# A change to a kernel

A Trainium2 kernel in raw Bass for eight cores. Each change is traced through the code before it is run; then its result is given, and at the end why.

## The inputs

From the reference program:

~~~python
kernel_name = 'mk_recurrent_d1_jaxref_2048_f595e0'
def setup_inputs(seed: int = 0):
    np.random.seed(seed)
    _w = jnp.asarray
    def _L0_attn_setup():
        import jax, jax.numpy as jnp
        import numpy as np
        D_MODEL = 2048
        SSM_RANK = 8
        FFN_RANK = D_MODEL // 64
        EPS = 1e-05
        def _layernorm(x, gamma, beta):
            mu = jnp.mean(x, axis=-1, keepdims=True)
            var = jnp.var(x, axis=-1, keepdims=True)
            return (x - mu) * jax.lax.rsqrt(var + EPS) * gamma + beta
        def _ssm_scan(u, decay):
            a = jnp.broadcast_to(decay, u.shape)
            def combine(e1, e2):
                a1, b1 = e1
                a2, b2 = e2
                return (a1 * a2, a2 * b1 + b2)
            _, h = jax.lax.associative_scan(combine, (a, u), axis=1)
            return h
        key = jax.random.key(seed)
        ks = jax.random.split(key, 10)
        d, r, rf = (D_MODEL, SSM_RANK, FFN_RANK)
        sc = 0.01
        return {'x': jax.random.normal(ks[0], (4, 4096, d), dtype=jnp.float32), 'ln_gamma': jnp.ones((d,), jnp.float32), 'ln_beta': jnp.zeros((d,), jnp.float32), 'W_in': jax.random.normal(ks[1], (d, r), jnp.float32) * (1.0 / np.sqrt(d)), 'b_in': jnp.zeros((r,), jnp.float32), 'decay_logit': jax.random.normal(ks[2], (r,), jnp.float32), 'W_out': jax.random.normal(ks[3], (r, d), jnp.float32) * (1.0 / np.sqrt(r)), 'b_out': jnp.zeros((d,), jnp.float32), 'D_skip': jax.random.normal(ks[4], (d,), jnp.float32) * 0.1, 'W_down': jax.random.normal(ks[5], (d, rf), jnp.float32) * sc, 'b_down': jnp.zeros((rf,), jnp.float32), 'W_up': jax.random.normal(ks[6], (rf, d), jnp.float32) * sc, 'b_up': jnp.zeros((d,), jnp.float32)}
    _L0_attn_in = _L0_attn_setup()
    def _L0_ffn_setup():
        import jax, jax.numpy as jnp
        import numpy as np
        LHS_BITS = 8
        RHS_BITS = 8
        def fake_quant(x, bits, axes):
            qmax = 2.0 ** (bits - 1) - 1.0
            amax = jnp.max(jnp.abs(x), axis=axes, keepdims=True)
            scale = jnp.where(amax > 0, amax / qmax, jnp.ones_like(amax))
            q = jnp.clip(jnp.round(x / scale), -qmax, qmax) * scale
            return x + jax.lax.stop_gradient(q - x)
        key = jax.random.key(seed)
        k1, k2, k3 = jax.random.split(key, 3)
        B, S, D, F = (4, 2048, 2048, 2048)
        x = jax.random.normal(k1, (B, S, D), dtype=jnp.float32)
        kernel = jax.random.normal(k2, (D, F), dtype=jnp.float32) * (1.0 / np.sqrt(D))
        bias = jax.random.normal(k3, (F,), dtype=jnp.float32) * 0.02
        return {'x': x, 'kernel': kernel, 'bias': bias}
    _L0_ffn_in = _L0_ffn_setup()
    _d = {
        "L0_attn_x": _L0_attn_in["x"],
        "L0_attn_ln_gamma": _L0_attn_in["ln_gamma"],
        "L0_attn_ln_beta": _L0_attn_in["ln_beta"],
        "L0_attn_W_in": _L0_attn_in["W_in"],
        "L0_attn_b_in": _L0_attn_in["b_in"],
        "L0_attn_decay_logit": _L0_attn_in["decay_logit"],
        "L0_attn_W_out": _L0_attn_in["W_out"],
        "L0_attn_b_out": _L0_attn_in["b_out"],
        "L0_attn_D_skip": _L0_attn_in["D_skip"],
        "L0_attn_W_down": _L0_attn_in["W_down"],
        "L0_attn_b_down": _L0_attn_in["b_down"],
        "L0_attn_W_up": _L0_attn_in["W_up"],
        "L0_attn_b_up": _L0_attn_in["b_up"],
        "L0_ffn_kernel": _L0_ffn_in["kernel"],
        "L0_ffn_bias": _L0_ffn_in["bias"],
    }
    _x0 = _d["L0_attn_x"]
    _d["L0_attn_x"] = jax.random.normal(jax.random.fold_in(jax.random.key(seed), 1), (16, 2048, 2048), dtype=_x0.dtype)
    del _x0
    return _d
~~~

## The kernel

This version passes the check below.

~~~python
import numpy as np
import ml_dtypes
import concourse.bass as bass
import concourse.mybir as mybir
from concourse.bass_utils import run_bass_kernel_spmd
from contextlib import ExitStack
F32 = mybir.dt.float32
F16 = mybir.dt.float16
BF16 = mybir.dt.bfloat16
U8 = mybir.dt.uint8
I8 = mybir.dt.int8
OP = mybir.AluOpType
AF = mybir.ActivationFunctionType
AX = mybir.AxisListType.X
D = 2048
ND = 16
CH = 128
EPS = 1e-5
TINY = 1e-30
MAGIC = 1536.0
N_CORES = 8
NU = 73
class Queue:
    def __init__(self, sem, marks, every=True):
        self.sem, self.marks, self.every = sem, marks, every
        self.steps, self.count, self.dma_count = [], 0, {}
    def put(self, emit, *after, mark=None, prev=False):
        after = list(after)
        if prev:
            after.append((self.sem, self.count))
        up = None
        if self.every or mark is not None:
            self.count += 1
            up = (self.sem, 1)
            if mark is not None:
                assert mark not in self.marks, mark
                self.marks[mark] = (self.sem, self.count)
        self.steps.append((emit, after, up))
    def dma(self, emit, sem, *after, mark=None):
        self.dma_count[sem] = self.dma_count.get(sem, 0) + 16
        if mark is not None:
            self.marks[mark] = (sem, self.dma_count[sem])
        self.steps.append((emit, list(after), (sem, 16)))
    def run(self, eng):
        passed = {}
        for emit, after, up in self.steps:
            need = {}
            for a in after:
                if a is None:
                    continue
                sem, value = self.marks[a] if isinstance(a, str) else a
                if value > passed.get(sem, 0) and value > need.get(sem, 0):
                    need[sem] = value
            todo = list(need.items())
            for sem, value in todo[:-1]:
                eng.wait_ge(sem, value)
            inst = emit(eng)
            if todo:
                inst.wait_op(todo[-1][0], todo[-1][1], "sem-ge")
            if up is not None:
                inst.then_inc(up[0], up[1])
            passed.update(need)
def build_nc(n_seq, seq_len):
    NCH = n_seq * seq_len // CH
    nc = bass.Bass("TRN2", target_bir_lowering=False)
    def din(name, shape, dt=F32):
        return nc.dram_tensor(name, shape, dt, kind="ExternalInput").ap()
    dx = din("L0_attn_x", [n_seq, seq_len, D])
    dker = din("L0_ffn_kernelT", [D, D])
    dcst = din("c_small", [128, 1024])
    dbig = din("c_big", [128, 2560])
    dout = nc.dram_tensor("out", [n_seq, seq_len, D], F32, kind="ExternalOutput").ap()
    es = ExitStack()
    def sb(name, shape, dt):
        return es.enter_context(nc.sbuf_tensor(name, shape, dt))
    def ps(name, shape, dt):
        return es.enter_context(nc.psum_tensor(name, shape, dt))
    def semaphore(name):
        return es.enter_context(nc.semaphore(name))
    with es:
        kq = sb("kq", [128, ND * D], BF16)
        x_t = [sb(f"x{i}", [128, D], F32) for i in range(4)]
        xc_t = [sb(f"xc{i}", [128, D], F32) for i in range(2)]
        t1 = sb("t1", [128, D], F32)
        g_t = sb("g", [128, D], F32)
        sc_bc = sb("sc_bc", [128, D], F32)
        brow = sb("brow", [128, D], F32)
        ccol = sb("ccol", [128, 1], F32)
        q8 = sb("q8", [128, D], U8)
        bq = sb("bq", [128, ND], F32)
        junk = sb("junk", [128, D], BF16)
        zix = sb("zix", [128, 2 * D], BF16)
        z_t, ix16 = zix[:, 0:D], zix[:, D:2 * D].bitcast(F16)
        spare = sb("spare", [128, 2 * D], BF16)
        ixb, diag = spare[:, 0:D], spare[:, D:2 * D]
        zT2 = sb("zT2", [128, 2 * D], BF16)
        ixT2 = sb("ixT2", [128, 2 * D], BF16)
        zT = [zT2[:, 0:D], zT2[:, D:2 * D]]
        ixT = [ixT2[:, 0:D], ixT2[:, D:2 * D]]
        k16 = [junk[:].bitcast(F16), sb("k16", [128, D], F16)[:]]
        wcat = sb("wcat", [128, ND * 80], BF16)
        gext = sb("gext", [128, ND * 34], BF16)
        waT = sb("waT", [128, ND * 10], BF16)
        wout4 = sb("wout4", [128, 512], BF16)
        wup2 = sb("wup2", [128, 1024], BF16)
        bw = sb("bw", [128, ND * 40], F32)
        cst = sb("cst", [128, 1024], F32)
        eyef = cst[:, 0:128]
        wint, woT, wdnt = cst[:, 128:256], cst[:, 256:384], cst[:, 384:896]
        cols, bcol = cst[:, 896:960], cst[:, 960:976]
        b40, logit = cst[:, 976:1016], cst[:, 1016:1017]
        gd = sb("gd", [128, 3 * ND], F32)
        eye16 = sb("eye16", [128, 128], F16)
        eyeb = sb("eyeb", [128, 128], BF16)
        onesf = sb("onesf", [128, 128], F32)
        onesb = sb("onesb", [128, 128], BF16)
        wg = sb("wg", [9, 34], BF16)
        c40 = sb("c40", [128, 40], F32)
        dec = sb("dec", [128, 4], F32)
        decay = sb("decay", [128, CH], F32)
        kst = sb("kst", [128, 4 * ND], F32)
        bst = sb("bst", [128, 8], F32)
        bcq = sb("bcq", [128, ND], I8)
        bcf = sb("bcf", [128, ND], F32)
        c1536 = sb("c1536", [128, 1], F32)
        cneg = sb("cneg", [128, 1], F32)
        cm1536 = sb("cm1536", [128, 1], F32)
        cm1 = sb("cm1", [128, 1], F32)
        uS = sb("uS", [128, 128], F32)
        h_t = [sb(f"h{i}", [128, CH], F32) for i in range(4)]
        haug_t = [sb(f"haug{i}", [128, CH], BF16) for i in range(2)]
        a33 = sb("a33", [128, 34], F32)
        b33 = sb("b33", [128, 34], F32)
        gsum = sb("gsum", [128, 32], F32)
        bws = sb("bws", [128, 40], F32)
        hfS = sb("hfS", [128, 128], F32)
        hfaug = sb("hfaug", [128, CH], BF16)
        t24 = sb("t24", [128, 24], F32)
        st_t = [sb(f"st{i}", [128, 32], F32) for i in range(3)]
        ln_t = [sb(f"ln{i}", [128, 16], F32) for i in range(3)]
        kq3 = kq[:].rearrange("p (j f) -> p j f", f=D)
        wo_st, be_st = (ixT[1].bitcast(F32)[:, a:a + 512] for a in (0, 512))
        wu_st, sk_st = zT[1].bitcast(F32), q8[:].bitcast(F32)
        px = ps("px", [128, D], F32)
        py = [ps(f"py{i}", [128, 512], F32) for i in range(2)]
        pu = ps("pu", [128, 512], F32)
        pt = ps("pt", [128, 512], F32)
        kstage = [px[:].bitcast(F16)[:, 1024 * b:1024 * (b + 1)] for b in range(4)]
        slots = [x_t[2], x_t[3], g_t, t1, xc_t[1], x_t[1], spare, x_t[2], x_t[3], g_t, t1, xc_t[1], spare, x_t[2], x_t[3], g_t]
        kslot = [v[:] if v is not spare else v[:].bitcast(F32) for v in slots]
        marks = {}
        P = Queue(semaphore("s_pe"), marks, every=False)
        V = Queue(semaphore("s_dve"), marks)
        S = Queue(semaphore("s_act"), marks)
        G = Queue(semaphore("s_pool"), marks)
        Y = Queue(semaphore("s_sp"), marks, every=False)
        d_c = semaphore("d_const")
        d_b = semaphore("d_big")
        d_k = [semaphore(f"d_k{i}") for i in range(ND)]
        d_x = [semaphore(f"d_x{i}") for i in range(4)]
        d_o = [semaphore(f"d_o{i}") for i in range(4)]
        d_z = [semaphore(f"d_z{i}") for i in range(2)]
        d_i = [semaphore(f"d_i{i}") for i in range(2)]
        def load_k(n):
            prior = max((m for m in range(n) if slots[m] is slots[n]), default=None)
            Y.dma(lambda e: e.dma_start(out=kslot[n], in_=dker[128 * n:128 * (n + 1), :]), d_k[n],
                      None if prior is None else f"kq16_{prior}", mark=f"k{n}")
        gam, bet, skp, bou = (cols[:, ND * i:ND * (i + 1)] for i in range(4))
        win3 = wint.rearrange("p (j r) -> p j r", r=8)
        wdn3 = wdnt.rearrange("p (j r) -> p j r", r=32)
        woT3 = woT.rearrange("p (j r) -> p j r", r=8)
        wcat3 = wcat[:].rearrange("p (j r) -> p j r", r=80)
        gext3 = gext[:].rearrange("p (j r) -> p j r", r=34)
        waT3 = waT[:].rearrange("p (j r) -> p j r", r=10)
        bw3 = bw[:].rearrange("p (j r) -> p j r", r=40)
        diag3 = diag.rearrange("p (j r) -> p j r", r=128)
        uS4 = uS[:].rearrange("p (q r) -> p q r", r=32)
        hfS2 = hfS[:].rearrange("p (q r) -> p q r", r=64)
        gdc, c1c = (gd[:, ND * i:ND * (i + 1)] for i in range(2))
        def over(col, n):
            return col.unsqueeze(2).to_broadcast([128, ND, n])
        def g_fills():
            G.put(lambda e: e.memset(c1536[:], MAGIC), mark="c1536")
            G.put(lambda e: e.memset(cneg[:], -0.5), mark="cneg")
            G.put(lambda e: e.memset(cm1536[:], -MAGIC), mark="cm1536")
            G.put(lambda e: e.memset(cm1[:], -1.0))
            G.put(lambda e: e.memset(onesf[:], 1.0))
            G.put(lambda e: e.memset(onesb[:], 1.0))
            G.put(lambda e: e.memset(uS[:], 0.0))
            G.put(lambda e: e.memset(uS4[:, :, 8:9], 1.0), prev=True, mark="uS_fill")
            G.put(lambda e: e.memset(hfS[:], 0.0), mark="hfS_fill")
            G.put(lambda e: e.memset(a33[:], 0.0))
            G.put(lambda e: e.memset(gext[:], 1.0), mark="gext_fill")
        def g_eyes():
            G.put(lambda e: e.tensor_copy(eye16[:], eyef), "consts", mark="eye16")
            G.put(lambda e: e.tensor_copy(eyeb[:], eyef), mark="eyeb")
        def g_piece(name):
            if name == "gext":
                G.put(lambda e: e.tensor_tensor(gext3[:, :, 0:32], wdn3, over(gam, 32), OP.mult), "consts", prev=True,
                      mark="gext0")
            elif name == "bw":
                G.put(lambda e: e.tensor_tensor(bw3[:, :, 0:8], win3, over(bet, 8), OP.mult))
                G.put(lambda e: e.tensor_tensor(bw3[:, :, 8:40], wdn3, over(bet, 32), OP.mult), mark="bw")
            elif name == "gd":
                G.put(lambda e: e.tensor_tensor(gdc, gam, skp, OP.mult))
                G.put(lambda e: e.tensor_tensor(c1c, bet, skp, OP.mult))
                G.put(lambda e: e.tensor_tensor(c1c, c1c, bou, OP.add), prev=True)
                G.put(lambda e: e.tensor_copy(waT3[:, :, 0:8], woT3))
                G.put(lambda e: e.tensor_copy(waT3[:, :, 8:9], c1c.unsqueeze(2)), prev=True)
            elif name == "scaled":
                G.put(lambda e: e.tensor_tensor(wdn3, wdn3, over(gam, 32), OP.mult), prev=True)
            elif name == "centred":
                G.put(lambda e: e.tensor_tensor(wdn3, wdn3, gsum[:].unsqueeze(1).to_broadcast([128, ND, 32]), OP.subtract),
                      "gsum", prev=True)
            elif name == "copies":
                G.put(lambda e: e.tensor_copy(wcat3[:, :, 8:40], wdn3), prev=True)
                G.put(lambda e: e.tensor_copy(gext3[:, :, 0:32], wdn3), mark="folded")
            elif name == "wcat":
                G.put(lambda e: e.tensor_tensor(wcat3[:, :, 40:72], wdn3, over(gdc, 32), OP.mult), prev=True)
                G.put(lambda e: e.tensor_tensor(wcat3[:, :, 0:8], win3, over(gam, 8), OP.mult))
                G.put(lambda e: e.tensor_copy(wcat3[:, :, 72:73], gdc.unsqueeze(2)), mark="wcat")
            elif name == "fills":
                G.put(lambda e: e.memset(hfS2[:, :, 32:33], 1.0), "ccol_t", mark="fills")
            elif name == "wout":
                G.put(lambda e: e.tensor_tensor(be_st, be_st, sk_st, OP.mult), "big")
                G.put(lambda e: e.tensor_tensor(wout4[:], wo_st, be_st, OP.add), prev=True, mark="wout4")
            elif name == "wup":
                G.put(lambda e: e.tensor_copy(wup2[:], wu_st), "big", mark="wup2")
            else:
                j = int(name[4:])
                G.put(lambda e, j=j: e.tensor_tensor(diag3[:, j:j + 4, :], eyef.unsqueeze(1).to_broadcast([128, 4, 128]),
                                                     over(gdc, 128)[:, j:j + 4, :], OP.mult), "kq16_12", prev=True,
                      mark="diag" if j == 12 else None)
        def s_decay():
            S.put(lambda e: e.activation(dec[:, 1:2], logit, AF.Exp, bias=0.0, scale=-1.0), "consts", mark="dec_exp")
            S.put(lambda e: e.activation(dec[:, 0:1], logit, AF.Silu, bias=0.0, scale=1.0), "consts")
        def v_decay():
            V.put(lambda e: e.memset(decay[:], 1.0))
            V.put(lambda e: e.tensor_single_scalar(dec[:, 2:3], dec[:, 1:2], 1.0, OP.add), "dec_exp")
            V.put(lambda e: e.reciprocal(dec[:, 3:4], dec[:, 2:3]), prev=True)
            V.put(lambda e: e.tensor_scalar(decay[:], decay[:], dec[:, 3:4], None, OP.mult), prev=True, mark="decay")
        def v_bws():
            V.put(lambda e: e.tensor_reduce(bws[:], bw[:].rearrange("p (j r) -> p r j", r=40), AX, OP.add), "bw", mark="bws")
        def p_sums():
            for j in range(ND):
                P.put(lambda e, j=j: e.matmul(pt[:, 0:32], onesb[:], gext3[:, j, 0:32], start=(j == 0),
                                              stop=(j == ND - 1), skip_group_check=True), "gext0", "bmax",
                      mark="cs_mm" if j == ND - 1 else None)
            P.put(lambda e: e.matmul(py[0][:, 0:40], onesf[:], bws[:], start=True, stop=True, skip_group_check=True), "bws",
                  mark="c40_mm")
        def v_sums():
            V.put(lambda e: e.tensor_single_scalar(gsum[:], pt[:, 0:32], 1.0 / D, OP.mult), "cs_mm", mark="gsum")
            V.put(lambda e: e.tensor_tensor(c40[:], py[0][:, 0:40], b40, OP.add), "c40_mm", "consts", mark="c40")
            V.put(lambda e: e.tensor_copy(hfS2[:, :, 0:32], c40[:, 8:40].unsqueeze(1).to_broadcast([128, 2, 32])),
                  "hfS_fill", prev=True, mark="hfS_c")
            P.put(lambda e: e.transpose(pt[:, 0:CH], hfS[:], eyef), "hfS_c", "gsum", "consts", mark="ccol_t")
        def v_ccol():
            V.put(lambda e: e.tensor_copy(ccol[:], pt[:, 0:1]), "ccol_t", mark="ccol")
        def bias_numbers():
            V.put(lambda e: e.tensor_reduce(bst[:, 0:1], bcol, AX, OP.max, apply_absolute_value=True), "consts",
                  mark="bmax1")
            P.put(lambda e: e.transpose(pt[:, 0:CH], bst[:, 0:1].to_broadcast([128, 128]), eyef), "bmax1",
                  mark="bmaxT")
        def bias_scaled():
            V.put(lambda e: e.tensor_reduce(bst[:, 1:2], pt[:, 0:CH], AX, OP.max), "bmaxT", mark="bmax")
            V.put(lambda e: e.tensor_scalar(bst[:, 2:3], bst[:, 1:2], 0.0, 127.0, OP.is_equal, OP.mult), prev=True)
            V.put(lambda e: e.tensor_tensor(bst[:, 1:2], bst[:, 1:2], bst[:, 2:3], OP.add), prev=True)
            V.put(lambda e: e.tensor_scalar(bst[:, 3:4], bst[:, 1:2], TINY, 1.0 / 127.0, OP.max, OP.mult), prev=True)
            V.put(lambda e: e.reciprocal(bst[:, 4:5], bst[:, 3:4]), prev=True)
            V.put(lambda e: e.tensor_scalar(bcq[:], bcol, bst[:, 4:5], None, OP.mult), prev=True)
            V.put(lambda e: e.tensor_scalar(bcf[:], bcq[:], bst[:, 3:4], None, OP.mult), prev=True, mark="bcf")
        kam, kinv, ksc, kis = (kst[:, ND * i:ND * (i + 1)] for i in range(4))
        def k_max(n):
            V.put(lambda e: e.tensor_reduce(kam[:, n:n + 1], kslot[n], AX, OP.max, apply_absolute_value=True), f"k{n}",
                  mark=f"kmax{n}")
        def k_scale(n):
            c = slice(n, n + 1)
            G.put(lambda e: e.tensor_scalar(kis[:, c], kam[:, c], TINY, None, OP.is_le), f"kmax{n}")
            G.put(lambda e: e.tensor_tensor(kis[:, c], kis[:, c], kam[:, c], OP.add), prev=True)
            G.put(lambda e: e.tensor_scalar(ksc[:, c], kis[:, c], 1.0 / 127.0, None, OP.mult), prev=True)
            G.put(lambda e: e.tensor_tensor(kinv[:, c], ksc[:, c], cm1[:], OP.pow), prev=True, mark=f"kinv{n}")
        def k_quant(n):
            free = f"T_k{n - 2}_1" if n >= 2 else None
            if n in by_pool:
                G.put(lambda e: e.tensor_scalar(k16[n % 2], kslot[n], kinv[:, n:n + 1], MAGIC, OP.mult, OP.add), free, prev=True,
                      mark=f"kq16_{n}")
            else:
                S.put(lambda e: e.activation(k16[n % 2], kslot[n], AF.Identity, bias=c1536[:], scale=kinv[:, n:n + 1]),
                      f"kinv{n}", "c1536", free, mark=f"kq16_{n}")
        by_pool = (4, 7, 10, 13)
        turns = ["k0", "k1", "k2", "i0", "k3", "k4", "z0", "k5", "k6", "k7", "k8", "k9", "k10", "k11", "k12", "z1", "k13", "i1",
                 "k14", "k15"]
        def turn(m):
            kind, n = turns[m][0], int(turns[m][1:])
            src = k16[n % 2] if kind == "k" else z_t if kind == "z" else ix16
            eye = eyeb if kind == "z" else eye16
            ready = {"k": f"kq16_{n}", "z": f"z{n}", "i": f"ix16_{n}"}[kind]
            for j in range(ND):
                h = j // 8
                out = kstage[2 * (m % 2) + h][:, 128 * (j % 8):128 * (j % 8) + 128]
                P.put(lambda e, j=j, out=out: e.transpose(out.bitcast(BF16) if kind == "z" else out,
                                                          src[:, 128 * j:128 * (j + 1)], eye[:]),
                      ready, "eyeb", f"C_{turns[m - 2]}_{h}" if m >= 2 else None,
                      mark=f"T_{turns[m]}_{h}" if j % 8 == 7 else None)
        def back(m, engine):
            kind, n = turns[m][0], int(turns[m][1:])
            for h in range(2):
                if (engine is V) != (kind == "i" or kind == "k" and h == 1):
                    continue
                src = kstage[2 * (m % 2) + h].rearrange("p (j f) -> p j f", f=128)
                if kind == "k":
                    out = kq3[:, 8 * h:8 * h + 8, 128 * n:128 * (n + 1)]
                else:
                    out = (zT if kind == "z" else ixT)[n][:, 1024 * h:1024 * (h + 1)].rearrange("p (j f) -> p j f", f=128)
                done = (f"T_{turns[m]}_{h}", "wup2" if turns[m] in ("z1", "i1") else None)
                if engine is V:
                    V.put(lambda e, out=out, src=src: e.tensor_single_scalar(out, src, -MAGIC, OP.add), *done,
                          mark=f"C_{turns[m]}_{h}")
                elif kind == "z":
                    S.put(lambda e, out=out, src=src: e.activation(out, src.bitcast(BF16), AF.Identity, bias=0.0, scale=1.0),
                          *done, mark=f"C_{turns[m]}_{h}")
                else:
                    S.put(lambda e, out=out, src=src: e.activation(out, src, AF.Identity, bias=cm1536[:], scale=1.0), *done,
                          "cm1536", mark=f"C_{turns[m]}_{h}")
        def k_rows(q):
            c = slice(4 * q, 4 * q + 4)
            V.put(lambda e: e.tensor_tensor(bq[:, c], bcf[:, c], kinv[:, c], OP.mult), "bcf", f"kinv{4 * q + 3}",
                  mark=f"bz{q}")
            for b in range(4):
                P.put(lambda e, b=b: e.transpose(pu[:, 128 * b:128 * (b + 1)],
                                                 bq[:, 4 * q + b:4 * q + b + 1].to_broadcast([128, 128]), eyef),
                      f"bz{q}", "wg" if q == 3 else f"brow{q - 1}" if q else None, mark=f"bzT{q}" if b == 3 else None)
            for b in range(4):
                P.put(lambda e, b=b: e.transpose(pt[:, 128 * b:128 * (b + 1)],
                                                 ksc[:, 4 * q + b:4 * q + b + 1].to_broadcast([128, 128]), eyef),
                      f"kinv{4 * q + 3}", f"sc{q - 1}" if q else "ccol", mark=f"ksT{q}" if b == 3 else None)
        def s_rows(q):
            S.put(lambda e: e.activation(brow[:, 512 * q:512 * (q + 1)], pu[:], AF.Identity, bias=0.0, scale=1.0),
                  f"bzT{q}", mark=f"brow{q}")
            S.put(lambda e: e.activation(sc_bc[:, 512 * q:512 * (q + 1)], pt[:], AF.Identity, bias=0.0, scale=1.0),
                  f"ksT{q}", mark=f"sc{q}")
        def p_wg():
            for j in range(ND):
                P.put(lambda e, j=j: e.matmul(pu[0:9, 0:33], waT3[:, j, 0:9], gext3[:, j, 0:33], start=(j == 0),
                                              stop=(j == ND - 1), skip_group_check=True),
                      "folded", "brow2", mark="wg_mm" if j == ND - 1 else None)
        def v_wg():
            V.put(lambda e: e.tensor_copy(wg[:, 0:33], pu[0:9, 0:33]), "wg_mm", mark="wg")
        def p_px_init():
            for q in range(4):
                P.put(lambda e, q=q: e.matmul(px[:, 512 * q:512 * (q + 1)], onesb[:], kq[:, 0:512], start=True, stop=True,
                                              skip_group_check=True), f"C_k14_{q}" if q < 2 else f"C_k15_{q - 2}",
                      mark=f"px_init{q}")
        def place(c):
            return c % n_seq, (c // n_seq) * CH
        def cell(c):
            return st_t[c % 3], ln_t[c % 3]
        def load_x(c):
            s, t0 = place(c)
            Y.dma(lambda e: e.dma_start(out=x_t[c % 4][:], in_=dx[s, t0:t0 + CH, :]), d_x[c % 4],
                  f"o{c - 4}" if c >= 4 else f"kq16_{(0, 5, 13, 14)[c]}" if c >= 1 else None, mark=f"x{c}")
        def v_stats(c, half):
            for q in (2 * half, 2 * half + 1):
                V.put(lambda e, q=q: e.bn_stats(t24[:, 6 * q:6 * q + 6], x_t[c % 4][:, 512 * q:512 * (q + 1)]), f"x{c}")
        def v_mean(c):
            st, _ = cell(c)
            V.put(lambda e: e.bn_aggr(st[:, 0:2], t24[:]), f"g{c - 3}" if c >= 3 else None,
                  f"r2_{c - 3}" if c >= 3 else None, prev=True, mark=f"mv{c}")
            V.put(lambda e: e.tensor_single_scalar(st[:, 2:3], st[:, 0:1], -1.0, OP.mult), prev=True, mark=f"nm{c}")
        def g_norm(c):
            st, ln = cell(c)
            G.put(lambda e: e.tensor_scalar(ln[:, 0:1], st[:, 1:2], EPS, None, OP.add), f"mv{c}",
                  f"a33_{c - 3}" if c >= 3 else None, f"seed{c - 3}_3" if c >= 3 else None)
            G.put(lambda e: e.tensor_tensor(ln[:, 1:2], ln[:, 0:1], cneg[:], OP.pow), prev=True)
            G.put(lambda e: e.tensor_tensor(ln[:, 2:3], st[:, 1:2], ln[:, 1:2], OP.mult), prev=True)
            G.put(lambda e: e.tensor_tensor(ln[:, 3:4], ln[:, 2:3], ln[:, 1:2], OP.mult), prev=True)
            G.put(lambda e: e.tensor_scalar(ln[:, 4:5], ln[:, 3:4], EPS, None, OP.add), prev=True)
            G.put(lambda e: e.tensor_tensor(ln[:, 5:6], ln[:, 4:5], cneg[:], OP.pow), prev=True)
            G.put(lambda e: e.tensor_tensor(ln[:, 6:7], ln[:, 4:5], ln[:, 5:6], OP.mult), prev=True)
            G.put(lambda e: e.tensor_tensor(ln[:, 7:8], ln[:, 0:1], ln[:, 1:2], OP.mult), prev=True, mark=f"ln{c}")
        def g_z(c):
            _, ln = cell(c)
            G.put(lambda e: e.tensor_scalar(z_t, xc_t[c % 2][:], ln[:, 1:2], ln[:, 5:6], OP.mult, OP.mult),
                  f"xc{c}", f"T_z{c - 1}_1" if 1 <= c <= 2 else f"zT{c - 1}" if c else None, prev=True, mark=f"z{c}")
        def turn_z(c):
            Y.dma(lambda e: e.dma_start_transpose(zT[c % 2].rearrange("p (j t) -> p j t", t=CH), z_t),
                  d_z[c % 2], f"z{c}", f"p1_{c - 2}" if c >= 2 else None, mark=f"zT{c}")
        def s_center(c):
            st, _ = cell(c)
            S.put(lambda e: e.activation(xc_t[c % 2][:], x_t[c % 4][:], AF.Identity, bias=st[:, 2:3], scale=1.0),
                  f"nm{c}", f"x{c}", f"z{c - 2}" if c >= 2 else "kq16_11" if c else None,
                  f"inv{c - 2}" if c >= 2 else None, f"seed{c - 2}_3" if c >= 2 else None, mark=f"xc{c}")
        def v_amax(c):
            st, ln = cell(c)
            V.put(lambda e: e.tensor_reduce(st[:, 3:4], xc_t[c % 2][:], AX, OP.max, apply_absolute_value=True), f"xc{c}")
            V.put(lambda e: e.tensor_scalar(st[:, 3:4], st[:, 3:4], TINY, 1.0 / 127.0, OP.max, OP.mult), prev=True)
            V.put(lambda e: e.reciprocal(st[:, 4:5], st[:, 3:4]), prev=True, mark=f"inv{c}")
            V.put(lambda e: e.tensor_scalar(st[:, 6:7], st[:, 3:4], ln[:, 1:2], 1.0 / 127.0, OP.mult, OP.mult), f"ln{c}")
            V.put(lambda e: e.tensor_scalar(st[:, 5:6], st[:, 4:5], ln[:, 7:8], None, OP.mult), f"inv{c}",
                  f"pb{c - 3}_3" if c >= 3 else None, mark=f"inv0_{c}")
        def s_quant_x(c):
            st, _ = cell(c)
            S.put(lambda e: e.activation(ix16, xc_t[c % 2][:], AF.Identity, bias=c1536[:], scale=st[:, 4:5]),
                  f"inv{c}", f"T_i{c - 1}_1" if 1 <= c <= 2 else f"ixb{c - 1}" if c else "c1536", mark=f"ix16_{c}")
        def v_ixb(c):
            V.put(lambda e: e.tensor_single_scalar(ixb, ix16, -MAGIC, OP.add), f"ix16_{c}",
                  f"ixT{c - 1}" if c >= 3 else None, mark=f"ixb{c}")
            Y.dma(lambda e: e.dma_start_transpose(ixT[c % 2].rearrange("p (j t) -> p j t", t=CH), ixb),
                  d_i[c % 2], f"ixb{c}", f"y{c - 2}_3" if c >= 2 else None, mark=f"ixT{c}")
        def s_bias(c, q):
            st, _ = cell(c)
            S.put(lambda e: e.activation(py[q % 2][:], brow[:, 512 * q:512 * (q + 1)], AF.Identity, bias=0.0,
                                         scale=st[:, 5:6]),
                  f"inv0_{c}", f"brow{q}" if c == 0 else None,
                  f"e{c}_{q - 2}" if q >= 2 else f"e{c - 1}_{q + 2}" if c >= 1 else f"py_init{q}", mark=f"pb{c}_{q}")
        def p_py_init():
            for b in range(2):
                P.put(lambda e, b=b: e.matmul(py[b][:], onesb[:], kq[:, 0:512], start=True, stop=True, skip_group_check=True),
                      "C_k3_0", "c40", mark=f"py_init{b}")
        def p_half(c, q, half):
            bank = py[q % 2]
            turned = (f"C_k{4 * q + 3}_0", f"C_k{4 * q + 3}_1") if c == 0 and half == 0 else ()
            lies = f"C_i{c}_1" if c < 2 else f"ixT{c}"
            for j in range(8 * half, 8 * half + 8):
                P.put(lambda e, j=j: e.matmul(
                    bank[:], ixT[c % 2][:, 128 * j:128 * (j + 1)], kq[:, D * j + 512 * q:D * j + 512 * (q + 1)],
                    start=False, stop=(j == ND - 1), skip_group_check=True),
                      lies if j == 0 else None, f"pb{c}_{q}" if j == 0 else None, *(turned if j == 0 else ()),
                      mark=f"y{c}_{q}" if j == ND - 1 else None)
        def v_evac(c, q):
            st, _ = cell(c)
            V.put(lambda e: e.tensor_tensor_reduce(
                t1[:, 512 * q:512 * (q + 1)], py[q % 2][:], sc_bc[:, 512 * q:512 * (q + 1)], 1.0,
                0.0 if q == 0 else st[:, 7 + q:8 + q], OP.mult, OP.max, st[:, 8 + q:9 + q]),
                  f"y{c}_{q}", f"q8_{c - 1}" if c >= 1 else "kq16_10", f"sc{q}" if c == 0 else None,
                  f"e{c}_{q - 1}" if q else None, mark=f"e{c}_{q}")
        def v_ymax(c):
            st, _ = cell(c)
            V.put(lambda e: e.tensor_scalar(st[:, 12:13], st[:, 11:12], TINY, 1.0 / 127.0, OP.max, OP.mult), f"e{c}_3")
            V.put(lambda e: e.reciprocal(st[:, 13:14], st[:, 12:13]), prev=True)
            V.put(lambda e: e.tensor_scalar(st[:, 14:15], st[:, 12:13], st[:, 6:7], 127.0, OP.mult, OP.mult), mark=f"ym{c}")
        def s_gate(c):
            st, _ = cell(c)
            S.put(lambda e: e.activation(q8[:], t1[:], AF.Relu, bias=0.0, scale=st[:, 13:14]), f"ym{c}", mark=f"q8_{c}")
            S.put(lambda e: e.activation(g_t[:], q8[:], AF.Silu, bias=0.0, scale=st[:, 14:15]),
                  f"add{c - 1}" if c >= 1 else "kq16_15", prev=True, mark=f"g{c}")
        def s_seed(c):
            _, ln = cell(c)
            for q in range(4):
                S.put(lambda e, q=q: e.activation(px[:, 512 * q:512 * (q + 1)], xc_t[c % 2][:, 512 * q:512 * (q + 1)],
                                                  AF.Identity, bias=0.0, scale=ln[:, 1:2]),
                      f"ln{c}", f"xc{c}", f"sg{c - 1}_{q}" if c >= 1 else f"px_init{q}", mark=f"seed{c}_{q}")
        def p_low(c):
            zt = zT[c % 2]
            for j in range(ND):
                P.put(lambda e, j=j: e.matmul(pu[:, 0:NU], zt[:, 128 * j:128 * (j + 1)], wcat3[:, j, 0:NU],
                                              start=(j == 0), stop=(j == ND - 1), skip_group_check=True),
                      (f"C_z{c}_1" if c < 2 else f"zT{c}") if j == 0 else None, "wcat" if c == 0 else None,
                      (f"b33_{c - 1}" if c >= 1 else "brow3") if j == 0 else None, mark=f"pu{c}" if j == ND - 1 else None)
        def p_skip(c):
            zt = zT[c % 2]
            for j in range(ND):
                P.put(lambda e, j=j: e.matmul(px[:, 128 * j:128 * (j + 1)], zt[:, 128 * j:128 * (j + 1)],
                                              diag[:, 128 * j:128 * (j + 1)], start=False, stop=True,
                                              skip_group_check=True),
                      f"seed{c}_{j // 4}" if j % 4 == 0 else None, "diag" if c == 0 else None, mark=f"p1_{c}" if j == ND - 1 else None)
        def v_low(c):
            _, ln = cell(c)
            V.put(lambda e: e.tensor_tensor(uS4[:, :, 0:8], pu[:, 0:8].unsqueeze(1).to_broadcast([128, 4, 8]),
                                            c40[:, 0:8].unsqueeze(1).to_broadcast([128, 4, 8]), OP.add), f"pu{c}",
                  "uS_fill", "c40", f"uT{c - 1}" if c >= 1 else None, mark=f"uS{c}")
            V.put(lambda e: e.tensor_scalar(a33[:, 0:32], pu[:, 8:40], ln[:, 6:7], None, OP.mult), f"ln{c}",
                  f"b33_{c - 1}" if c >= 1 else None, mark=f"a33_{c}")
        def p_uT(c):
            P.put(lambda e: e.transpose(pt[:, 0:CH], uS[:], eyef), f"uS{c}",
                  f"hfa{c - 1}" if c >= 1 else "sc3", mark=f"uT{c}")
        def v_scan(c):
            first = c < n_seq
            V.put(lambda e: e.tensor_tensor_scan(h_t[c % 4][:], decay[:], pt[:, 0:CH],
                                                 0.0 if first else h_t[(c - n_seq) % 4][:, CH - 1:CH], OP.mult, OP.add),
                  f"uT{c}", f"hc{c - n_seq}" if not first else "decay", mark=f"scan{c}")
            V.put(lambda e: e.tensor_copy(haug_t[c % 2][:], h_t[c % 4][:]), f"p3_{c - 2}" if c >= 2 else None, prev=True,
                  mark=f"hc{c}")
        def p_out(c):
            row = haug_t[c % 2]
            P.put(lambda e: e.matmul(pu[:, 40:73], row[0:9, :], wg[:, 0:33], start=False, stop=True,
                                     skip_group_check=True), f"hc{c}", "wg", f"a33_{c}", mark=f"hg{c}")
            for q in range(4):
                P.put(lambda e, q=q: e.matmul(px[:, 512 * q:512 * (q + 1)], row[32 * q:32 * q + 9, :],
                                              wout4[32 * q:32 * q + 9, :], start=False, stop=True,
                                              skip_group_check=True), "wout4" if c == 0 else None,
                      mark=f"p3_{c}" if q == 3 else None)
        def s_square(c):
            st, _ = cell(c)
            S.put(lambda e: e.activation(junk[:], px[:], AF.Square, bias=0.0, scale=float(D) ** -0.5,
                                         accum_out=st[:, 16:17]), f"p3_{c}", mark=f"sq{c}")
        def v_proj(c):
            V.put(lambda e: e.tensor_tensor(b33[:, 0:33], pu[:, 40:73], a33[:, 0:33], OP.add), f"hg{c}",
                  f"a33_{c}", f"r2_{c - 1}" if c >= 1 else None, f"hfS{c - 1}" if c >= 1 else None, mark=f"b33_{c}")
        def g_rstd2(c):
            st, _ = cell(c)
            G.put(lambda e: e.tensor_scalar(st[:, 17:18], b33[:, 32:33], b33[:, 32:33], 1.0 / (D * D), OP.mult, OP.mult),
                  f"b33_{c}")
            G.put(lambda e: e.tensor_scalar(st[:, 18:19], st[:, 17:18], EPS, None, OP.subtract), prev=True)
            G.put(lambda e: e.tensor_tensor(st[:, 19:20], st[:, 16:17], st[:, 18:19], OP.subtract), f"sq{c}", prev=True)
            G.put(lambda e: e.tensor_tensor(st[:, 20:21], st[:, 19:20], cneg[:], OP.pow), prev=True, mark=f"r2_{c}")
        def v_hidden(c):
            st, _ = cell(c)
            V.put(lambda e: e.tensor_scalar(hfS2[:, :, 0:32], b33[:, 0:32].unsqueeze(1).to_broadcast([128, 2, 32]),
                                            st[:, 20:21], None, OP.mult), f"r2_{c}", f"b33_{c}", "fills",
                  f"hfT{c - 1}" if c >= 1 else None, mark=f"hfS{c}")
        def p_hfT(c):
            P.put(lambda e: e.transpose(pt[:, 0:CH], hfS[:], eyef), f"hfS{c}", f"scan{c}", mark=f"hfT{c}")
        def v_hfa(c):
            V.put(lambda e: e.tensor_scalar(hfaug[:], pt[:, 0:CH], ccol[:], 0.0, OP.add, OP.max), f"hfT{c}", "ccol",
                  f"p5_{c - 1}" if c >= 1 else None, mark=f"hfa{c}")
        def p_up(c):
            for q in range(4):
                r, k = 64 * (q % 2), 512 * (q // 2)
                P.put(lambda e, q=q, r=r, k=k: e.matmul(px[:, 512 * q:512 * (q + 1)], hfaug[r:r + 33, :],
                                                        wup2[r:r + 33, k:k + 512], start=False, stop=True,
                                                        skip_group_check=True), f"hfa{c}", f"sq{c}",
                      "wup2" if c == 0 else None, mark=f"p5_{c}" if q == 3 else None)
        def v_gated(c):
            for q in range(4):
                V.put(lambda e, q=q: e.tensor_tensor(g_t[:, 512 * q:512 * (q + 1)], px[:, 512 * q:512 * (q + 1)],
                                                     g_t[:, 512 * q:512 * (q + 1)], OP.mult),
                      f"p5_{c}", f"g{c}", mark=f"sg{c}_{q}")
        def g_add(c):
            for q in range(4):
                G.put(lambda e, q=q: e.tensor_tensor(x_t[c % 4][:, 512 * q:512 * (q + 1)],
                                                     x_t[c % 4][:, 512 * q:512 * (q + 1)],
                                                     g_t[:, 512 * q:512 * (q + 1)], OP.add),
                      f"sg{c}_{q}", f"xc{c}", mark=f"add{c}" if q == 3 else f"add{c}_{q}")
        def store(c):
            s, t0 = place(c)
            Y.dma(lambda e: e.dma_start(out=dout[s, t0:t0 + CH, :], in_=x_t[c % 4][:]), d_o[c % 4], f"add{c}",
                  mark=f"o{c}")
        load_k(0)
        load_k(1)
        Y.dma(lambda e: e.dma_start(out=cst[:], in_=dcst), d_c, mark="consts")
        load_x(0)
        for n in range(2, 12):
            load_k(n)
        for o, a, b in ((wo_st, 0, 512), (be_st, 512, 1024), (sk_st, 1024, 1536), (wu_st, 1536, 2560)):
            Y.dma(lambda e, o=o, a=a, b=b: e.dma_start(out=o, in_=dbig[:, a:b]), d_b, mark="big")
        load_x(1)
        for n in range(12, 16):
            load_k(n)
        load_x(2)
        load_x(3)
        g_fills()
        def scaled(n):
            k_max(n)
            k_scale(n)
            if n in by_pool:
                k_quant(n)
        def step(m, ahead=None):
            kind, n = turns[m][0], int(turns[m][1:])
            if ahead is not None:
                scaled(ahead)
            if kind == "k" and n not in by_pool:
                k_quant(n)
            if m >= 1:
                back(m - 1, S)
                back(m - 1, V)
            turn(m)
        scaled(0)
        scaled(1)
        g_eyes()
        step(0)
        bias_numbers()
        v_stats(0, 0)
        v_stats(0, 1)
        v_mean(0)
        g_norm(0)
        k_quant(1)
        turn(1)
        s_center(0)
        back(0, S)
        scaled(2)
        back(0, V)
        s_decay()
        g_piece("gext")
        v_amax(0)
        step(2)
        s_quant_x(0)
        step(3, 3)
        g_z(0)
        step(4, 4)
        g_piece("bw")
        v_decay()
        bias_scaled()
        step(5, 5)
        g_piece("gd")
        v_bws()
        p_sums()
        step(6, 6)
        v_sums()
        step(7, 7)
        g_piece("scaled")
        v_ccol()
        k_rows(0)
        step(8, 8)
        g_piece("centred")
        s_rows(0)
        p_py_init()
        s_bias(0, 0)
        p_half(0, 0, 0)
        p_half(0, 0, 1)
        step(9, 9)
        k_rows(1)
        g_piece("copies")
        v_stats(1, 0)
        v_stats(1, 1)
        v_mean(1)
        step(10, 10)
        s_rows(1)
        g_piece("wout")
        s_bias(0, 1)
        step(11, 11)
        g_norm(1)
        p_half(0, 1, 0)
        p_half(0, 1, 1)
        step(12, 12)
        g_piece("wcat")
        step(13, 13)
        s_center(1)
        k_rows(2)
        v_evac(0, 0)
        v_amax(1)
        g_z(1)
        step(14, 14)
        s_quant_x(1)
        s_rows(2)
        s_bias(0, 2)
        g_piece("wup")
        v_evac(0, 1)
        p_wg()
        step(15, 15)
        g_piece("diag0")
        v_wg()
        p_half(0, 2, 0)
        step(16)
        p_half(0, 2, 1)
        g_piece("diag4")
        k_rows(3)
        step(17)
        g_piece("diag8")
        s_rows(3)
        step(18)
        g_piece("diag12")
        g_piece("fills")
        step(19)
        back(19, S)
        back(19, V)
        s_bias(0, 3)
        p_px_init()
        p_low(0)
        p_half(0, 3, 0)
        v_low(0)
        p_uT(0)
        s_seed(0)
        p_skip(0)
        v_evac(0, 2)
        v_scan(0)
        p_half(0, 3, 1)
        p_out(0)
        v_stats(2, 0)
        v_stats(2, 1)
        v_mean(2)
        v_proj(0)
        s_square(0)
        s_bias(1, 0)
        s_center(2)
        s_bias(1, 1)
        g_norm(2)
        g_rstd2(0)
        g_z(2)
        turn_z(2)
        for i in range(1, NCH + 1):
            b, a, m = i + 2 < NCH, i + 1 < NCH, i < NCH
            v_evac(i - 1, 3)
            v_ymax(i - 1)
            s_gate(i - 1)
            if m:
                p_half(i, 0, 0)
                p_low(i)
            if a:
                v_amax(i + 1)
                s_quant_x(i + 1)
            if m:
                s_bias(i, 2)
                p_half(i, 0, 1)
            if i == 1:
                v_hidden(0)
                p_hfT(0)
                v_hfa(0)
            if m:
                v_low(i)
                v_evac(i, 0)
            v_gated(i - 1)
            g_add(i - 1)
            if m:
                s_seed(i)
                p_half(i, 1, 0)
                if i == 1:
                    p_up(0)
                p_uT(i)
            if a:
                v_ixb(i + 1)
            store(i - 1)
            if m:
                v_scan(i)
                p_half(i, 1, 1)
                v_evac(i, 1)
                p_half(i, 2, 0)
                p_skip(i)
                p_out(i)
                s_bias(i, 3)
                s_square(i)
                p_half(i, 2, 1)
            if b:
                v_stats(i + 2, 0)
            if m:
                v_proj(i)
                g_rstd2(i)
            if b:
                v_stats(i + 2, 1)
            if m:
                v_evac(i, 2)
            if a:
                s_bias(i + 1, 0)
            if b:
                v_mean(i + 2)
                s_center(i + 2)
                g_norm(i + 2)
            if a:
                s_bias(i + 1, 1)
            if i + 3 < NCH:
                load_x(i + 3)
            if b:
                g_z(i + 2)
                turn_z(i + 2)
            if m:
                p_half(i, 3, 0)
                v_hidden(i)
                p_hfT(i)
                v_hfa(i)
                p_half(i, 3, 1)
                p_up(i)
        with nc.Block() as block:
            @block.sync
            def _(sync):
                Y.run(sync)
                for s in range(4):
                    sync.wait_ge(d_o[s], 16 * len(range(s, NCH, 4)))
            @block.tensor
            def _(tensor):
                P.run(tensor)
            @block.vector
            def _(vector):
                V.run(vector)
            @block.scalar
            def _(scalar):
                S.run(scalar)
            @block.gpsimd
            def _(gpsimd):
                G.run(gpsimd)
    mybir.codegen_inst_isa_subclasses(nc)
    return nc
_CACHE = {}
def make_in_maps(inputs, n_cores=N_CORES):
    def arr(k):
        return np.asarray(inputs["L0_" + k], dtype=np.float32)
    def chunks(v):
        v = v.reshape(ND, 128, -1)
        return np.ascontiguousarray(v.transpose(1, 0, 2).reshape(128, -1))
    wout, wup = arr("attn_W_out"), arr("attn_W_up")
    wo4, be4, sk4 = (np.zeros((128, 512), np.float32) for _ in range(3))
    wu2 = np.zeros((128, 1024), np.float32)
    logit = np.full((128, 1), -88.0, np.float32)
    for q in range(4):
        f = slice(512 * q, 512 * (q + 1))
        wo4[32 * q:32 * q + 8] = wout[:, f]
        wo4[32 * q + 8] = arr("attn_b_out")[f]
        be4[32 * q + 8] = arr("attn_ln_beta")[f]
        sk4[32 * q + 8] = arr("attn_D_skip")[f]
        logit[32 * q:32 * q + 8, 0] = arr("attn_decay_logit")
        r, k = 64 * (q % 2), 512 * (q // 2)
        wu2[r:r + 32, k:k + 512] = wup[:, f]
        wu2[r + 32, k:k + 512] = arr("attn_b_up")[f]
    b40 = np.broadcast_to(np.concatenate([arr("attn_b_in"), arr("attn_b_down")]), (128, 40))
    small = np.zeros((128, 1024), np.float32)
    parts = [np.eye(128, dtype=np.float32), chunks(arr("attn_W_in")), chunks(wout.T), chunks(arr("attn_W_down"))]
    parts += [chunks(arr("attn_" + k)) for k in ("ln_gamma", "ln_beta", "D_skip", "b_out")]
    parts += [chunks(arr("ffn_bias")), b40, logit]
    small[:, 0:1017] = np.concatenate(parts, axis=1)
    big = np.concatenate([wo4, be4, sk4, wu2], axis=1)
    base = {
        "L0_ffn_kernelT": np.ascontiguousarray(arr("ffn_kernel").T),
        "c_small": small,
        "c_big": np.ascontiguousarray(big),
    }
    x = np.asarray(inputs["L0_attn_x"])
    n_seq = x.shape[0] // n_cores
    return [{**base, "L0_attn_x": np.ascontiguousarray(x[i * n_seq:(i + 1) * n_seq])} for i in range(n_cores)]
def kernel(**inputs):
    x = np.asarray(inputs["L0_attn_x"])
    B, S, _ = x.shape
    n_seq = B // N_CORES
    key = (n_seq, S)
    if key not in _CACHE:
        _CACHE[key] = build_nc(n_seq, S)
    nc = _CACHE[key]
    in_maps = make_in_maps(inputs)
    res = run_bass_kernel_spmd(nc, in_maps, core_ids=list(range(N_CORES)))
    return np.concatenate([r["out"] for r in res.results], axis=0)
~~~

## The check

Each version is built for the chip and then run in the instruction-level simulator with its race detector on. The run must end, and the outputs must be finite and agree with the reference within bounds. A version can fail by a data race, a semaphore race, a deadlock, NaN or inf, wrong values, a read of memory that it has not written, or a refusal by the build. The simulator fills memory that was never written with NaN and refuses most reads of bytes that still belong to an earlier tile.

## Change 1, to the kernel above

~~~diff
--- before.py
+++ after.py
@@ -288,8 +288,8 @@
                 S.put(lambda e: e.activation(k16[n % 2], kslot[n], AF.Identity, bias=c1536[:], scale=kinv[:, n:n + 1]),
                       f"kinv{n}", "c1536", free, mark=f"kq16_{n}")
         by_pool = (4, 7, 10, 13)
-        turns = ["k0", "k1", "k2", "i0", "k3", "k4", "z0", "k5", "k6", "k7", "k8", "k9", "k10", "k11", "k12", "z1", "k13", "i1",
-                 "k14", "k15"]
+        turns = ["k0", "k1", "k2", "i0", "k3", "k4", "z0", "k5", "k6", "k7", "k8", "k9", "k10", "k11", "k12", "k13", "z1", "k14",
+                 "i1", "k15"]
         def turn(m):
             kind, n = turns[m][0], int(turns[m][1:])
             src = k16[n % 2] if kind == "k" else z_t if kind == "z" else ix16
@@ -349,7 +349,7 @@
         def p_px_init():
             for q in range(4):
                 P.put(lambda e, q=q: e.matmul(px[:, 512 * q:512 * (q + 1)], onesb[:], kq[:, 0:512], start=True, stop=True,
-                                              skip_group_check=True), f"C_k14_{q}" if q < 2 else f"C_k15_{q - 2}",
+                                              skip_group_check=True), f"C_i1_{q}" if q < 2 else f"C_k15_{q - 2}",
                       mark=f"px_init{q}")
         def place(c):
             return c % n_seq, (c // n_seq) * CH
@@ -540,12 +540,12 @@
         load_k(1)
         Y.dma(lambda e: e.dma_start(out=cst[:], in_=dcst), d_c, mark="consts")
         load_x(0)
-        for n in range(2, 12):
+        for n in range(2, 13):
             load_k(n)
+        load_x(1)
         for o, a, b in ((wo_st, 0, 512), (be_st, 512, 1024), (sk_st, 1024, 1536), (wu_st, 1536, 2560)):
             Y.dma(lambda e, o=o, a=a, b=b: e.dma_start(out=o, in_=dbig[:, a:b]), d_b, mark="big")
-        load_x(1)
-        for n in range(12, 16):
+        for n in range(13, 16):
             load_k(n)
         load_x(2)
         load_x(3)
@@ -584,21 +584,21 @@
         g_piece("gext")
         v_amax(0)
         step(2)
+        g_piece("bw")
         s_quant_x(0)
         step(3, 3)
         g_z(0)
         step(4, 4)
-        g_piece("bw")
+        v_bws()
         v_decay()
         bias_scaled()
         step(5, 5)
         g_piece("gd")
-        v_bws()
         p_sums()
         step(6, 6)
+        g_piece("scaled")
         v_sums()
         step(7, 7)
-        g_piece("scaled")
         v_ccol()
         k_rows(0)
         step(8, 8)
@@ -611,41 +611,41 @@
         step(9, 9)
         k_rows(1)
         g_piece("copies")
+        step(10, 10)
+        s_rows(1)
+        s_bias(0, 1)
+        step(11, 11)
+        g_piece("wcat")
+        p_half(0, 1, 0)
+        p_half(0, 1, 1)
+        step(12, 12)
         v_stats(1, 0)
         v_stats(1, 1)
         v_mean(1)
-        step(10, 10)
-        s_rows(1)
-        g_piece("wout")
-        s_bias(0, 1)
-        step(11, 11)
+        v_evac(0, 0)
+        step(13, 13)
+        k_rows(2)
         g_norm(1)
-        p_half(0, 1, 0)
-        p_half(0, 1, 1)
-        step(12, 12)
-        g_piece("wcat")
-        step(13, 13)
         s_center(1)
-        k_rows(2)
-        v_evac(0, 0)
-        v_amax(1)
+        step(14, 14)
         g_z(1)
-        step(14, 14)
-        s_quant_x(1)
         s_rows(2)
         s_bias(0, 2)
+        v_evac(0, 1)
+        v_amax(1)
+        step(15, 15)
         g_piece("wup")
-        v_evac(0, 1)
+        g_piece("wout")
         p_wg()
-        step(15, 15)
+        s_quant_x(1)
+        p_half(0, 2, 0)
+        k_rows(3)
+        step(16)
+        v_wg()
         g_piece("diag0")
-        v_wg()
-        p_half(0, 2, 0)
-        step(16)
         p_half(0, 2, 1)
+        step(17)
         g_piece("diag4")
-        k_rows(3)
-        step(17)
         g_piece("diag8")
         s_rows(3)
         step(18)
@@ -682,9 +682,14 @@
             b, a, m = i + 2 < NCH, i + 1 < NCH, i < NCH
             v_evac(i - 1, 3)
             v_ymax(i - 1)
+            if i > 1:
+                v_hfa(i - 1)
             s_gate(i - 1)
             if m:
                 p_half(i, 0, 0)
+            if i > 1:
+                p_up(i - 1)
+            if m:
                 p_low(i)
             if a:
                 v_amax(i + 1)
@@ -745,10 +750,8 @@
             if m:
                 p_half(i, 3, 0)
                 v_hidden(i)
+                p_half(i, 3, 1)
                 p_hfT(i)
-                v_hfa(i)
-                p_half(i, 3, 1)
-                p_up(i)
         with nc.Block() as block:
             @block.sync
             def _(sync):
~~~

### Trace

1. Diff, in order.
- `turns`: tail becomes index 14 k12, 15 k13, 16 z1, 17 k14, 18 i1, 19 k15. This touches the px stages and k16, zT[1], ixT[1].
- `p_px_init`: banks 0 and 1 now wait for `C_i1_q`.
- Y queue: k12, then x1, now precede the four `d_b` loads.
- Start-up: `bw`, `v_bws`, `scaled` and `wcat` move; x1 statistics, `g_norm(1)`, `v_amax(1)` and `s_quant_x(1)` move later; `wout` moves from after step 10 to behind `wup`; `k_rows(3)` moves ahead of `v_wg`.
- Loop: `v_hfa` and `p_up` for chunk i-1 move to the head of trip i. `p_hfT(i)` follows `p_half(i, 3, 1)`.

2. px stages. Turn m writes stages 2*(m%2)+h, and stage b is px bank b. Turn 18 (i1) writes banks 0 and 1; turn 19 (k15) writes banks 2 and 3. The last readers of banks 0 and 1 are `C_i1_0` and `C_i1_1`, exactly the new waits. Turn 19 waits for `C_k14_h` (turn 17), whose stages it reuses. `back(m-1)` takes its names from the list, so all marks exist.

3. k16 buffers. k13 is by Pool in `scaled(13)` at step 13 and waits for `T_k11_1`; turn 13 is issued on P in that same step and its own inputs are kq16_11 (S) and turn 11's drains. k14 waits for `T_k12_1` (turn 14), k15 for `T_k13_1` (turn 15). Each wait names an earlier turn, so no cycle forms.

4. Y queue. `load_k(12)` goes to `spare`, prior user 6, wait `kq16_6`. `load_x(1)` waits for `kq16_5`, the only k slot in x_t[1]. Then the big loads run into ixT[1], zT[1] and q8. Does anything up to kq16_6 need "big"? Only the `wout` and `wup` pieces wait for it, and both sit after step 15. No cycle here.

5. Early pieces. `bw` reads win3 and wdn3 before `scaled` rewrites wdn3; `scaled` carries prev=True, which covers every earlier Pool count. `p_sums` reads gext3, not wdn3, and `copies` rewrites gext3 only after `centred` has waited for "gsum", behind "cs_mm". `wcat` begins with prev=True behind `copies`. `v_bws` waits for "bw", placed earlier on Pool. These hold.

6. x1 path. `s_center(1)` waits for nm1, x1 and kq16_11 (xc_t[1], slots 4 and 11). `g_norm(1)` waits for mv1, queued on V after step 12. `v_amax(1)` waits for xc1 and ln1, both queued earlier on their engines. `v_evac(0, 0)` writes t1 and waits for kq16_10, its last k user. Nothing loose.

7. `k_rows(3)` before `v_wg`: can it deadlock? P order is `p_wg`, `p_half(0, 2, 0)`, then the pu transposes that wait for "wg". V order is bz3 (bcf, kinv15), `C_k13_1` (T_k13_1, before `p_wg` on P), then `v_wg`, which waits for "wg_mm". None of V's needs lies behind the pu transposes. `p_half(0, 2, 0)` needs pb0_2, which needs e0_0, queued before step 13. It proceeds.

8. `wup` before `wout`. The staging views are `wo_st, be_st = (ixT[1].bitcast(F32)[:, a:a + 512] for a in (0, 512))`, so wo_st is bytes 0..2047 of ixT[1] and be_st bytes 2048..4095. `wout` reads and writes them:
`e.tensor_tensor(be_st, be_st, sk_st, OP.mult)`, then `e.tensor_tensor(wout4[:], wo_st, be_st, OP.add)`, marked "wout4".
The drain of turn i1 overwrites them: h=0 writes ixT[1][:, 0:1024] (bytes 0..2047), h=1 the other half. Its waits are `(f"T_{turns[m]}_{h}", "wup2" if turns[m] in ("z1", "i1") else None)`.
Before the change `wout` preceded `wup` on Pool, so the count at "wup2" included wout4, with prev=True on the final add. With N the Pool count at "wup2", the new positions are N+1 for the be_st product and N+2 for wout4. The drain on V waits only for N.

9. Does another path put N+2 before `C_i1_0`? The candidates are all Pool marks awaited on the way.
- T_i1 on P waits for ix16_1, eyeb and C_z1_h. ix16_1 on S waits for inv1 and T_i0_1. C_z1 on S waits for T_z1 and wup2.
- z1 is produced by `g_z(1)` after step 14, before `wup`.
- V waits for kinv15, from `scaled(15)`, before `wup`; "wg" comes through "folded", earlier still.
- `s_rows(3)` reaches bz3, kinv15, wg and sc2, none of them a Pool mark after "wup2".
- Later Pool marks are "diag" and "fills". "diag" is awaited by `p_skip(0)`, "fills" by `v_hidden(0)`, and "wout4" by `p_out(0)`, all after `back(18, V)` in step 19.
No path exists. Pool and Vector have independent instruction streams synchronised only by semaphores, as the Trainium skill's architecture page states. The V write to ixT[1] and Pool's accesses at N+1 and N+2 are unordered.

10. The other staging buffers. wu_st in zT[1] is read by `wup` itself and guarded by "wup2". sk_st in q8 is read at N+1; `q8_0` follows y0_3, which is behind `p_skip(0)` and its wait for "diag", so that one is ordered. Only ixT[1] is exposed.

11. Loop, trips 1, 2, last. Trip 1 keeps hidden/hfT/hfa(0) in place, with `p_up(0)` later. Trip 2: V runs evac 3, ymax, hfa(1); hfT(1) is already queued on P at the end of trip 1. P runs `p_half(2, 0, 0)`, then `p_up(1)` on hfa1 and sq1. `p_uT(2)` waits for hfa1 before overwriting pt, and `seed2_q` waits for sg1_q. Last trip, i = NCH: i > 1 still issues hfa and p_up, so `v_gated` gets its p5. No hang.

12. Weighing. No deadlock or missing mark appears. In time, Pool's two 512-wide operations would probably finish well before the i1 drain, so values may come out right, but the missing edge exists on every schedule and the race detector is on. The forecast is a data race on ixT[1] between the `wout` piece on Pool and `C_i1_0`/`C_i1_1` on Vector.

Verdict before the run: it fails with a data race (chance of passing: 8 in 100).

### Result

The version failed with a data race.

~~~text
RaceCondition: Single-core race (core 0)
WRITE(ixT2) without proper synchronization with prior op READ(ixT2) which is Pool instruction #121, but this WRITE is only synchronized with Pool instructions through #119.
Prior Instruction I-5913 :  PL TensorTensor wait:S[s_pool]>=116 out=[dt.bfloat16@wout4_set:[[512, 128], [1, 512]]] in=[dt.float32@ixT2_set+1024:[[2048, 128], [1, 512]], dt.float32@ixT2_set+1536:[[2048, 128], [1, 512]]] op=AluOpType.add  update:S[s_pool]++1
Current Instruction I-4195 : DVE TensorScalarPtr wait:S[s_pool]>=115 out=[dt.bfloat16@ixT2_set+2048:[[4096, 128], [1, 1024]]] in=[dt.float16@px_set:[[4096, 128], [1, 1024]], -1536] op0=AluOpType.add reverse0=False op1=AluOpType.bypass reverse1=False apply_transpose=False is_tensor_scalar_addr=False is_scalar_tensor_tensor=False is_tensor_tensor_scan=False negate_second_output=False  update:S[s_dve]++1
~~~

## Trying a fix

Steps 8 and 9 found this fault: N is 115, the `s_pool` wait of `C_i1_0` (through Pool instruction #119). Instruction #121, `wout4`'s add, waits for 116 and makes count 117. The i1 drains must wait for "wout4"; z1 needs only "wup2".

~~~diff
--- before.py
+++ after.py
@@ -313,5 +313,5 @@
                 else:
                     out = (zT if kind == "z" else ixT)[n][:, 1024 * h:1024 * (h + 1)].rearrange("p (j f) -> p j f", f=128)
-                done = (f"T_{turns[m]}_{h}", "wup2" if turns[m] in ("z1", "i1") else None)
+                done = (f"T_{turns[m]}_{h}", {"z1": "wup2", "i1": "wout4"}.get(turns[m]))
                 if engine is V:
                     V.put(lambda e, out=out, src=src: e.tensor_single_scalar(out, src, -MAGIC, OP.add), *done,
~~~

Both i1 drains now follow Pool count 117, which is behind the product at 116 through its prev wait, so both halves of ixT[1] are covered. The z1 drain still follows the read of zT[1]. `wout` needs only "big" and earlier Pool work, none of it behind the i1 drain, so no cycle arises. The remaining risk is another fault in the moved start-up pieces or loop head that this race hid. Chance of passing: 88 in 100.

The patched version passed the check.

The pass confirms, in the simulator and not on a chip, that with "wout4" awaited the drains of i1 follow both `wout` operations; the check reported no second fault in the moved lines. The patch cures the fault and keeps the change's order of `wup` and `wout`. It gives up no legal overlap, since both i1 drains overwrite bytes that `wout` still uses. No hunk of the change was run alone, so none is proven singly.

## Why change 1 failed

The deciding rule comes from the code: a mark is a count, and it covers only work queued up to it. In the original kernel `wout` preceded `wup`, so the wait for "wup2" protected ixT[1] as well. The Trainium skill's architecture page says that engines run in parallel and are ordered only by semaphores, so the chip has the hazard too: a late add would read drained integers as weights.

The trace in hindsight. The forecast of a data race was right. Step 8 decided it, by setting the awaited count against the places of the product and the add, and step 9 then ruled out an indirect path. Step 12's "would probably finish well before the i1 drain" is a timing guess that the runs do not test. The message settles the missing edge for `C_i1_0`; for `C_i1_1` over `be_st` it follows from the code, since the message does not name that drain. The patched version's pass supports, in the simulator, the closures on turn order, `k_rows(3)` and the moved `v_hfa` and `p_up`.

To carry over. When queued pieces are reordered on an engine whose marks are counts on one semaphore, list every wait on a mark whose piece moved relative to its neighbours, and check that each buffer's last earlier use, read or write, still lies at or before a count that the next conflicting access awaits, directly or through the waits of other engines, as step 10 found for q8.
